# A change to a kernel

A Trainium2 kernel in raw Bass. Each change is traced through the code before it is run; then its result is given, and at the end why.

## The inputs

The reference program's inputs, by name, type and shape:

~~~text
L0_attn_hidden_states: float32 [4, 512, 512]
L0_attn_Wq: float32 [512, 2048]
L0_attn_Wk: float32 [512, 2048]
L0_attn_Wv: float32 [512, 2048]
L0_attn_Wo: float32 [2048, 512]
L0_attn_bo: float32 [512]
L0_ffn_gate_w: float32 [8, 512]
L0_ffn_gate_proj_w: float32 [8, 256, 512]
L0_ffn_up_proj_w: float32 [8, 256, 512]
L0_ffn_down_proj_w: float32 [8, 512, 256]
L0_c: float32 [4, 512]
L0_wmod: float32 [512, 3072]
L1_attn_W_in: float32 [1024, 512]
L1_attn_W_out: float32 [512, 1024]
L1_attn_A_theta: float32 [2, 512, 16]
L1_attn_B_real: float32 [2, 512, 16]
L1_attn_B_imag: float32 [2, 512, 16]
L1_attn_C_real: float32 [2, 512, 16]
L1_attn_C_imag: float32 [2, 512, 16]
L1_attn_norm_w: float32 [512]
L1_ffn_w_gate: float32 [512, 2048]
L1_ffn_w_up: float32 [512, 2048]
L1_ffn_w_down: float32 [2048, 512]
L1_c: float32 [4, 512]
L1_wmod: float32 [512, 3072]
~~~

## The kernel

This version passes the check below. Parts that the changes do not touch are left out, as marked.

~~~python
from contextlib import ExitStack
import concourse.bass as bass
from concourse import mybir
F32 = mybir.dt.float32
F32R = mybir.dt.float32r
BF16 = mybir.dt.bfloat16
I32 = mybir.dt.int32
U32 = mybir.dt.uint32
ALU = mybir.AluOpType
ACT = mybir.ActivationFunctionType
AX_X = mybir.AxisListType.X
P = 128
NB = 4
S = 512
H = 512
NT = S // P
NC = H // P
GA = 8
GE = 8
GD = 4
HD = 64
VW = 2 * HD + 2
# ... lines 23 to 26 left out
HI, LO = 0, 1
# ... lines 28 to 32 left out
BASE_B = NSA * GA
BASE_D = BASE_B + NSB * GE
def layernorms(stage, g, b):
    nxt = {"A": 1, "B": 2}.get(stage)
    if stage == "C":
        return (2, b + 2) if b < 2 else (3, b - 2)
    if isinstance(g, int) and g == 0 and b < 2:
        return {"A": 0, "B": 1, "D": 3}[stage], b + 2
    if nxt and isinstance(g, int) and g == 7 and b >= 2:
        return nxt, b - 2
    return None
# ... lines 44 to 54 stand in the diff
    if isinstance(g, int) and g == 0:
        return {"A": None, "B": ("A", GA - 1, 3), "C": ("B", GE - 1, 3), "D": None}[stage]
    return stage, g - 1, 3
def plan_ring():
    at, n = {("ln", 0, 0, 0): 0, ("ln", 0, 0, 1): 2, ("ln", 0, 1, 0): 4, ("ln", 0, 1, 1): 6}, 8
    for stage, groups in (("A", GA), ("B", GE), ("C", 1), ("D", GD)):
        for g in range(groups):
            for b in range(NB):
                tail, ln = tail_of(stage, g, b), layernorms(stage, g, b)
                parts = [("tail", *tail)] if tail else []
                if ln:
                    halves = [("ln", *ln, 0), ("ln", *ln, 1)]
                    parts = {"A": halves[:1] + parts + halves[1:], "B": halves[:1] + parts + halves[1:],
                             "C": parts + halves, "D": halves + parts}[stage]
                for part in parts:
                    at[part] = n
                    n += NT if part[0] == "tail" else NC // 2
                rt = routed(stage, g, b)
                if rt is not None:
                    at[("rt", rt)] = n
                    n += 1
    at[("tail", "D", GD - 1, 3)] = n
    return at
RING = plan_ring()
def ln_end(k, b):
    return RING[("ln", k, b, 1)] + NC // 2
def ring_at(stage, g, b):
# ... lines 82 to 84 left out
def ring_before(stage, g, b):
    tail = tail_of(stage, g, b)
# ... lines 87 to 108 left out
def build(nc, x_in, wa, wbe, wdn, winout, coef, cT, wmod0, wmod1, gwT, bo, norm_w, out, rows_d):
    with ExitStack() as ctx:
# ... lines 111 to 116 left out
        stage = sb("stage", [P, 2, 1024])
        tmp = sb("tmp", [P, 2, S])
        row = sb("row", [P, 2, H])
        xn = sb("xn", [P, NT, H])
        ident = sb("ident", [P, P])
# ... lines 122 to 124 left out
        kcoef = sb("kcoef", [P, 8])
        st6 = sb("st6", [P, NT, 6])
        mv = sb("mv", [P, NT, 2])
        ve = sb("ve", [P, NT])
        na = sb("na", [P, NT])
        rstd = sb("rstd", [P, NT])
# ... lines 131 to 142 left out
        def shared(makers):
            outs = []
            for maker in makers:
                with ExitStack() as part:
                    outs.append(maker(lambda name, shape, dt=F32: part.enter_context(
                        nc.sbuf_tensor(name, shape, dt))))
            return outs
# ... lines 150 to 156 stand in the diff
            return a("wm", [P, 4, NC * H]), a("cin", [P, 5, 8, DS])
        def over_a(a):
            return (a("kt", [P, 2, 2, 256], F32R), a("vt", [P, 2, 2, 2, VW], F32R), a("qt", [P, 2, 2, S], F32R),
                    a("ot", [P, 2, 2, S], F32R), a("kvb", [P, 2, 2, 2, P], F32R), a("rr", [P, 2, S]),
                    a("bor", [P, H]))
        def over_b(a):
            return (a("sg", [P, 2, S]), a("pr", [P, 2, S]), a("ab", [P, 2, 2, S], F32R),
                    a("Wd", [P, 2, 2, 512], F32R), a("crow", [P, 3, H]), a("sqj", [P, S], BF16),
# ... lines 165 to 167 left out
        ((wm, cin), (kt, vt, qt, ot, kvb, rr, bor), (sg, pr, ab, Wd, crow, sqj, ct),
         (hh, mx, fl, ad)) = shared([over_pro, over_a, over_b, over_d])
        hold3 = sb("hold3", [P, 9000])
        wkv = W1a[:, :].rearrange("p (s c n) -> p s c n", s=2, c=NC)
        wq = W1b[:, 0:2048].rearrange("p (s c n) -> p s c n", s=2, c=NC)
        wo = W1b[:, 2048:4096].rearrange("p (s c n) -> p s c n", s=2, c=2)
        gu = W2[:, :].rearrange("p (i s u c n) -> p i s u c n", i=2, s=2, u=2, c=NC)
        M = W1b[:, :].rearrange("p (s c n) -> p s c n", s=2, c=NC)
# ... lines 176 to 181 stand in the diff
        YB = [0, 1, 4, 5, 6, 7]
        x_in_s = [sem(f"x_loaded{b}") for b in range(NB)]
        small_loaded = sem("small_loaded")
        bo_loaded = sem("bo_loaded")
# ... lines 186 to 205 left out
        crow_full = [sem(f"crow_full{i}") for i in range(3)]
        ring_full = sem("ring_full")
        ring_read = sem("ring_read")
# ... lines 209 to 212 left out
        pq_mul = sem("pq_mul")
        pq_sum = sem("pq_sum")
        pq_add = sem("pq_added")
# ... lines 216 to 235 left out
        m_loaded = [sem(f"m_loaded{i}") for i in range(4)]
        m_scaled = sem("m_scaled")
# ... lines 238 to 245 left out
        y_read = sem("c_y_read")
        c_add = sem("c_x_added")
# ... lines 248 to 259 left out
        def _(sp):
# ... lines 261 to 269 left out
            def raw(n, j, src, size):
                if not (isinstance(n, int) and n < 2):
                    sp.wait_ge(split_done, n - 1)
                sp.dma_start(stage[:, j % 2, 0:size], src).then_inc(stage_full[j % 2], 16)
# ... lines 274 to 281 left out
            def pro():
# ... lines 283 to 293 left out
                sp.dma_start(rows_d.rearrange("k b n -> b k n"), prow[:, :, :]).then_inc(rows_stored, 16)
# ... lines 295 to 306 left out
            def m_load(n):
                if n >= 4:
                    sp.wait_ge(m_used, n - 3)
                else:
                    sp.wait_ge(pj_full, 6 * NB * GA)
                sp.dma_start(mstage[:, n % 4, :], winout[n % 8]).then_inc(m_loaded[n % 4], 16)
# ... lines 313 to 338 left out
            def store(b):
                sp.wait_ge(ring_done, RING[("tail", "D", GD - 1, b)] + NT)
# ... lines 341 to 348 left out
        def _(pe):
# ... lines 350 to 357 left out
            def ring_slot(n, par):
                if not (isinstance(n, int) and n < 2):
                    pe.wait_ge(ring_read, n - 1)
                return TAIL[par]
            def par_of(stage, g, b, t):
                base = RING[("tail", stage, g if isinstance(g, int) else 1, b)]
                return (base + t) % 2
            def ln_transposes(ln, half):
                if ln is None:
                    return
                k, b = ln
                if half == 0:
                    pe.wait_ge(xn_ready, ln_index(k, b) + 1)
                for i in range(2):
# ... lines 372 to 378 stand in the diff
            def router(b):
                n = RING[("rt", b)]
                need_h(1, b)
                pe.wait_ge(gw_ready, 1)
                o = ring_slot(n, n % 2)
                for t in range(NT):
                    for c in range(NC):
                        last = mm3(o[:, t * 8:(t + 1) * 8], hcol(c, b, t), lambda s, c=c: gw[:, s, c, :],
                                   c == 0, c == NC - 1)
                last.then_inc(ring_full, 1)
            def extras(stage_, g, b):
                rt = routed(stage_, g, b)
                if rt is not None:
                    router(rt)
            def pro():
                pe.wait_ge(silu_c, 1)
                cols, rows = COL_KIND, ROW_PART
                for n in range(12):
# ... lines 397 to 399 left out
                    if kind in cols:
                        k, sc = 2 * layer + cols[kind] // 2, cols[kind] % 2
                        o = bank[0 if k == 0 else 1]
                        for m in range(NC):
                            at = ((k % 4) * 2 + sc) * 16 + m * NB
                            for c in range(NC):
                                last = pe.matmul(o[:, at:at + NB], w[:, c, m * P:(m + 1) * P],
                                                 scT[:, layer, c, :], start=c == 0, stop=c == NC - 1)
                        last.then_inc(col_full, 1)
                    if (layer, kind) in rows:
# ... lines 410 to 412 left out
                        for c in range(NC):
                            last = pe.matmul(bank[6 + i % 2][0:NB, :], scT[:, layer, c, :], w[:, c, :],
                                             start=c == 0, stop=c == NC - 1)
                        last.then_inc(rowp_full, 1)
# ... lines 417 to 420 left out
            def tail_a(g, b, n0):
# ... lines 422 to 425 left out
                for t in range(NT):
                    o = ring_slot(n0 + t, par_of("A", g, b, t))
                    for c in range(2):
                        last = mm3(o[:, :], lambda h, c=c: ot[:, h, c, t * P:(t + 1) * P],
                                   lambda h, c=c: wo[:, h, c, :], c == 0, c == 1)
                    last.then_inc(ring_full, 1)
            def tails(stage_, g, b):
                tail = tail_of(stage_, g, b)
# ... lines 434 to 437 left out
            def step_a(g, b):
                s = g * NB + b
                first = isinstance(g, int) and g == 0
# ... lines 441 to 446 left out
                def accumulate(t):
# ... lines 448 to 450 left out
                    for pair in range(2):
                        last = mm3(bank[4][:, pair * VW:(pair + 1) * VW],
# ... lines 453 to 455 left out
                    last.then_inc(kvmm, 1)
                for t in range(NT):
                    if not (first and b == 0 and t < 2):
                        pe.wait_ge(pj_lo, s * 6 + (t - 1))
                    for c in range(NC):
                        last = mm3(bank[t % 2][:, :], hcol(c, b, t), lambda h, c=c: wkv[:, h, c, :],
                                   c == 0, c == NC - 1)
                    last.then_inc(pj_full, 1)
# ... lines 464 to 467 left out
                for pair in range(2):
                    pe.wait_ge(pj_lo, s * 6 + (3 + pair))
                    for c in range(NC):
                        last = mm3(bank[pair][:, :], lambda h, c=c: wq[:, h, c, pair * P:(pair + 1) * P],
                                   hrow(c, b), c == 0, c == NC - 1)
                    last.then_inc(pj_full, 1)
# ... lines 474 to 486 left out
            def tail_b(e, b, n0):
# ... lines 488 to 491 left out
                for t in range(NT):
                    o = ring_slot(n0 + t, par_of("B", e, b, t))
                    for i in range(2):
                        last = mm3(o[:, :], lambda h, i=i: ab[:, h, i, t * P:(t + 1) * P],
                                   lambda h, i=i: Wd[:, h, i, :], i == 0, i == 1)
                    last.then_inc(ring_full, 1)
            def step_b(e, b):
                s = e * NB + b
                first = isinstance(e, int) and e == 0
                if first:
                    need_h(1, b)
                for i in range(2):
                    if b == 0:
                        pe.wait_ge(split_done, e * NSB + (BASE_B + i + 1))
                    if first and b == 0:
                        pe.wait_ge(pj_lo, 6 * NB * GA)
                        pe.wait_ge(r_max, 2 * NB * GA)
                    else:
                        pe.wait_ge(b_p, s * 2 + (i - 1))
                    for u, o, full in ((0, bank[i], bg_full), (1, bank[4 + i], bu_full)):
                        for c in range(NC):
                            last = mm3(o[:, :], lambda h, c=c: gu[:, i, h, u, c, :], hrow(c, b),
                                       c == 0, c == NC - 1)
                        last.then_inc(full, 1)
# ... lines 516 to 520 left out
                if first:
                    for n in range(4 * b, 4 * b + 4):
                        half, ic = n // 8, n % 8
                        pe.wait_ge(m_scaled, n + 1)
                        if n == 0:
                            pe.wait_ge(o_lo, 2 * NB * GA)
                        if n == 8:
                            pe.wait_ge(m_lo, 2)
                        for j in range(2):
                            m = 2 * half + j
                            last = pe.matmul(bank[6 + j][:, :], mstage[:, n % 4, m * P:(m + 1) * P],
                                             mstage[:, n % 4, 512:1024], start=ic == 0, stop=ic == 7)
                        last.then_inc(m_used, 1)
            def step_c(b):
                need_h(2, b)
                if b == 0:
                    pe.wait_ge(m_lo, 4)
                    pe.wait_ge(b_p, 2 * NB * GE)
                tails("C", 0, b)
                for t in range(NT):
# ... lines 541 to 543 left out
                    for c in range(NC):
                        last = mm3(bank[YB[n % 6]][:, :], hcol(c, b, t), lambda h, c=c: M[:, h, c, :],
                                   c == 0, c == NC - 1)
                    last.then_inc(y_full, 1)
                for half in range(2):
                    ln_transposes(layernorms("C", 0, b), half)
            def tail_d(g, b, n0):
# ... lines 551 to 554 left out
                for t in range(NT):
                    o = ring_slot(n0 + t, par_of("D", g, b, t))
                    for r in range(4):
                        last = mm3(o[:, :], lambda h, r=r: ad[:, r, h, t * P:(t + 1) * P],
                                   lambda h, r=r: wdd[:, h, r, :], r == 0, r == 3)
                    last.then_inc(ring_full, 1)
            def step_d(g, b):
                s = g * NB + b
                first = isinstance(g, int) and g == 0
# ... lines 564 to 567 left out
                for r in range(4):
# ... lines 569 to 572 left out
                    for u, o, full in ((0, bank[r % 2], dg_full), (1, bank[4 + r % 2], du_full)):
                        for c in range(NC):
                            last = mm3(o[:, :], lambda h, c=c: gud[r // 2][:, r % 2, h, u, c, :], hrow(c, b),
                                       c == 0, c == NC - 1)
                        last.then_inc(full, 1)
                    if b == 0 and r in (1, 2):
                        ln_transposes(layernorms("D", g, b), r - 1)
                if b > 0:
                    ln_transposes(layernorms("D", g, b), 0)
                    ln_transposes(layernorms("D", g, b), 1)
                tails("D", g, b)
            def epi():
                tail_d(GD - 1, 3, RING[("tail", "D", GD - 1, 3)])
            walk(pe, pro, step_a, step_b, step_c, step_d, epi)
        @block.scalar
        def _(act):
            def load_row(stage_, g, b):
                kind = {"A": R_GA0, "B": R_GB0, "D": R_GB1}[stage_]
                if stage_ == "A" and isinstance(g, int) and g == 0:
                    if b == 0:
                        act.wait_ge(rows_stored, 16)
                    if b >= 2:
                        act.wait_ge(ring_read, RING[("tail", "A", 0, b - 2)] + NT)
                elif isinstance(g, int) and g == 0 and b < 2:
                    prev = {"B": ("A", GA - 1), "D": ("B", GE - 1)}[stage_]
                    act.wait_ge(ring_read, RING[("tail", *prev, b + 2)] + NT)
                elif b >= 2:
                    act.wait_ge(ring_read, ring_at(stage_, g, b - 2) + NT)
# ... lines 601 to 607 stand in the diff
                act.wait_ge(stage_full[j % 2], count)
                act.activation(dst, stage[:, j % 2, 0:size], ACT.Copy).then_inc(split_hi, 1)
            def split_a(g, j):
                dst = (W1a[:, 0:1024], W1a[:, 1024:2048], W1b[:, 0:1024], W1b[:, 2048:3072])[j]
                wsplit(g * 32 + 16 * (j // 2 + 1), j, dst, 1024)
            def split_b(e, j):
                dst = (W2[:, 0:1024], W2[:, 2048:3072], Wd[:, HI, 0, :], Wd[:, HI, 1, :])[j]
                wsplit(e * 32 + (8 * BASE_B + 16 * (j // 2 + 1)), j, dst, (1024, 1024, 512, 512)[j])
            def split_d(g, j):
                w = (W1a, W1a, W1b, W1b)[j] if j < 4 else None
                dst = w[:, (j % 2) * 2048:(j % 2) * 2048 + 1024] if j < 4 else \
                    W2[:, (j - 4) * 1024:(j - 3) * 1024]
                wsplit(g * 48 + (8 * BASE_D + 16 * (j // 2 + 1)), j, dst, 1024)
            def ln_out(ln, half):
                if ln is None:
                    return
                k, b = ln
                n0 = RING[("ln", k, b, half)]
                if k < 2:
                    act.wait_ge(col_done, (2, 8)[k])
                if n0 > 0:
                    act.wait_ge(ring_read, n0)
                for i in range(2):
                    n, c = n0 + i, 2 * half + i
                    act.wait_ge(ring_full, n + 1)
                    if n >= 2:
                        act.wait_ge(ring_done, n - 1)
                    act.activation(tmp[:, n % 2, :], TAIL[n % 2][:, :], ACT.Identity,
                                   scale=modc[:, k, 1, c, b:b + 1], bias=modc[:, k, 0, c, b:b + 1]) \
                        .then_inc(ring_read, 1)
                    act.wait_ge(ring_read, n + 1)
                    act.activation(hT[:, HI, c, b * S:(b + 1) * S], tmp[:, n % 2, :], ACT.Copy) \
# ... lines 640 to 643 left out
            def extras(stage_, g, b):
                rt = routed(stage_, g, b)
                if rt is not None:
# ... lines 647 to 661 left out
            def crows(which, b):
                if b > 0 and which < 2:
                    act.wait_ge(pq_sum, NT * b)
                elif b > 0:
# ... lines 666 to 676 stand in the diff
            def step_a(g, b):
                s = g * NB + b
                first = isinstance(g, int) and g == 0
                last = isinstance(g, int) and g == GA - 1
                load_row("A", g, b)
                for t in range(NT):
                    act.wait_ge(pj_full, s * 6 + (t + 1))
                    if not (first and b == 0 and t < 2):
                        act.wait_ge(kvmm, s * 4 + (t - 1))
                    act.activation(kt[:, t % 2, HI, :], bank[t % 2][:, 0:256], ACT.Relu)
                    act.activation(vt[:, t % 2, HI, :, 0:P],
                                   bank[t % 2][:, 256:512].rearrange("p (a n) -> p a n", a=2), ACT.Copy) \
                        .then_inc(pj_hi, 1)
                if b == 3 and not last:
                    split_a(g + 1, 0)
                    split_a(g + 1, 1)
                if tail_of("A", g, b):
                    out_hi(s, 0)
                    out_hi(s, 1)
                for pair in range(2):
                    act.wait_ge(pj_full, s * 6 + (5 + pair))
                    if pair == 0 and not (first and b == 0):
                        act.wait_ge(nn_full, s * 4)
                    act.activation(qt[:, HI, pair, :], bank[pair][:, :], ACT.Relu).then_inc(pj_hi, 1)
                ln = layernorms("A", g, b)
# ... lines 702 to 706 left out
                for lo in (0, HD):
                    q = slice(lo, lo + HD)
                    act.activation(kvb[q, HI, :, 0, q], kv[q, :, q], ACT.Copy)
                    ins = act.activation(kvb[q, HI, :, 1, q], kv[q, :, P:P + 1].to_broadcast([HD, 2, HD]), ACT.Copy)
                ins.then_inc(kvb_hi, 1)
                ln_out(ln, 1)
                if b == 3:
                    if last:
# ... lines 715 to 718 left out
                if b == 0 and not first:
                    act.wait_ge(ring_full, ring_before("A", g, b) + NT)
                    split_a(g, 3)
                extras("A", g, b)
            def step_b(e, b):
                s = e * NB + b
                first = isinstance(e, int) and e == 0
                load_row("B", e, b)
                if first and b == 0:
                    for pair in range(2):
                        out_hi(NB * GA, pair)
                    act.wait_ge(kvmm, NT * NB * GA)
                for i in range(2):
                    act.wait_ge(bg_full, s * 2 + (i + 1))
                    if not (first and b == 0):
                        act.wait_ge(b_p, s * 2 + (i - 1))
                    act.activation(sg[:, i, :], bank[i][:, :], ACT.Silu).then_inc(b_silu, 1)
# ... lines 736 to 742 stand in the diff
                    act.wait_ge(ring_full, ring_before("B", e, b) + NT)
                for i in range(2):
                    act.wait_ge(b_p, s * 2 + (i + 1))
                    act.activation(ab[:, HI, i, :], pr[:, i, :], ACT.Copy).then_inc(b_hi, 1)
# ... lines 747 to 750 left out
                extras("B", e, b)
                if first and b in (1, 3):
                    for j in range(2):
                        m = (b - 1) + j
# ... lines 755 to 761 stand in the diff
                    act.wait_ge(y_full, n + 1)
                    if t == 0 and b > 0:
                        act.wait_ge(y_read, NT * b)
                    if n > 0:
# ... lines 766 to 768 left out
                ln_out(layernorms("C", 0, b), 0)
                ln_out(layernorms("C", 0, b), 1)
# ... lines 771 to 774 left out
            def step_d(g, b):
                s = g * NB + b
                first = isinstance(g, int) and g == 0
                ln = layernorms("D", g, b)
                load_row("D", g, b)
                def absolute(r):
                    act.wait_ge(d_h, s * 4 + (r + 1))
                    if r == 0:
                        if ln:
                            act.wait_ge(ring_full, ln_end(*ln))
                        if not (first and b == 0):
# ... lines 786 to 791 left out
                for r in range(4):
                    act.wait_ge(dg_full, s * 4 + (r + 1))
                    if first and b == 0 and r == 0:
                        act.wait_ge(ring_done, RING[("tail", "B", GE - 1, 3)] + NT)
                    if not (first and b == 0):
# ... lines 797 to 810 left out
                if tail_of("D", g, b):
                    act.wait_ge(ring_full, ring_before("D", g, b) + NT)
                if first and b == 0:
                    act.wait_ge(c_add, NT * NB)
                for r in range(4):
# ... lines 816 to 821 stand in the diff
        @block.vector
        def _(dve):
            def link(ins, sem_, count):
# ... lines 825 to 830 left out
            def take(n, par, after_act=False):
                if after_act:
                    dve.wait_ge(ring_read, n)
                dve.wait_ge(ring_full, n + 1)
                if not (isinstance(n, int) and n < 2):
                    dve.wait_ge(ring_done, n - 1)
            def inv_sqrt():
                seq(dve.tensor_scalar(rstd[:, :].bitcast(I32), ve[:, :].bitcast(I32), -0.5, MAGIC,
                                      ALU.mult, ALU.add), "ln")
                for _ in range(3):
                    seq(dve.tensor_tensor(na[:, :], ve[:, :], rstd[:, :], ALU.mult), "ln")
                    seq(dve.scalar_tensor_tensor(out=na[:, :], in0=na[:, :], scalar=-0.5, in1=rstd[:, :],
                                                 op0=ALU.mult, op1=ALU.mult), "ln")
                    seq(dve.scalar_tensor_tensor(out=rstd[:, :], in0=na[:, :], scalar=1.5, in1=rstd[:, :],
                                                 op0=ALU.add, op1=ALU.mult), "ln")
            def ln_stats(k, b, tiles):
                if 0 in tiles:
                    if k == 0:
                        dve.wait_ge(x_in_s[b], 16)
                    elif k == 3:
                        dve.wait_ge(c_add, NT * (b + 1))
                    else:
                        prev = {1: ("A", GA - 1), 2: ("B", GE - 1)}[k]
                        dve.wait_ge(ring_done, RING[("tail", *prev, b)] + NT)
                for t in tiles:
                    last = dve.bn_stats(st6[:, t, :], x[:, b * NT + t, :])
                seq(last, "ln")
                for t in tiles:
                    last = dve.bn_aggr(mv[:, t, :], st6[:, t, :])
                seq(last, "ln")
            def ln_rstd():
                seq(dve.tensor_scalar(ve[:, :], mv[:, :, 1], EPS, None, ALU.add), "ln")
                inv_sqrt()
            def ln_apply(k, b):
# ... lines 865 to 888 stand in the diff
                dve.tensor_copy(tmp[:, n % 2, 0:NT * 8], TAIL[n % 2][:, 0:NT * 8]).then_inc(ring_read, 1)
                dve.wait_ge(ring_done, n + 1)
                seq(dve.tensor_reduce(m4[:, 0, :], lg[:, :, :], AX_X, ALU.max), "rt")
# ... lines 892 to 894 left out
                seq(dve.tensor_reduce(m4[:, 0, :], pe8[:, :, :], AX_X, ALU.add), "rt")
                seq(dve.reciprocal(m4[:, 1, :], m4[:, 0, :]), "rt")
                seq(dve.tensor_tensor(pe8[:, :, :], pe8[:, :, :], m4[:, 1, :].unsqueeze(2).to_broadcast([P, NT, 8]),
                                      ALU.mult), "rt")
# ... lines 899 to 904 left out
                seq(dve.tensor_tensor(m4[:, 0, :], v8[:, :, 0], v8[:, :, 1], ALU.add), "rt")
                seq(dve.reciprocal(m4[:, 1, :], m4[:, 0, :]), "rt")
                seq(dve.tensor_tensor(sel[:, 0, :, :], sel[:, 0, :, :], sel[:, 1, :, :], ALU.add), "rt")
                seq(dve.tensor_tensor(pe8[:, :, :], pe8[:, :, :], m4[:, 1, :].unsqueeze(2).to_broadcast([P, NT, 8]),
# ... lines 909 to 917 stand in the diff
            def pro():
                for e in range(8):
                    dve.memset(iota8[:, e:e + 1], float(e))
                dve.wait_ge(small_loaded, 32)
                for j, other in ((1, 3), (2, 4)):
                    seq(dve.scalar_tensor_tensor(out=cin[:, j, :, :], in0=cin[:, 0, :, :], scalar=0.0,
                                                 in1=cin[:, j, :, :], op0=ALU.mult, op1=ALU.add), "p")
                    seq(dve.tensor_tensor(cin[:, j, :, :], cin[:, j, :, :], cin[:, other, :, :], ALU.mult), "p")
                seq(dve.tensor_tensor(cin[:, 1, :, :], cin[:, 1, :, :], cin[:, 2, :, :], ALU.subtract), "p")
                seq(dve.tensor_reduce(kcoef[:, :], cin[:, 1, :, :], AX_X, ALU.add), "p")
# ... lines 928 to 930 left out
                def columns(n, k, sc):
# ... lines 932 to 934 left out
                    dve.tensor_scalar(modc[:, k, sc, :, :], src, float(sc), None, ALU.add).then_inc(col_done, 1)
# ... lines 936 to 941 left out
                def gate(v, dst, done=None):
                    seq(dve.tensor_scalar(ptmp[:, 1, :], v, 0.0, 2.0, ALU.is_ge, ALU.mult), "p")
# ... lines 944 to 981 left out
            def tail_evac(stage_, g, b, t):
                tail = tail_of(stage_, g, b) if stage_ != "end" else ("D", GD - 1, 3)
# ... lines 984 to 993 left out
                if ts == "B":
                    dve.scalar_tensor_tensor(out=tmp[:, par, :], in0=TAIL[par][:, :],
                                             scalar=rwe[:, tb * NT + t:tb * NT + t + 1], in1=row[:, tb % 2, :],
                                             op0=ALU.mult, op1=ALU.mult).then_inc(ring_read, 1)
                elif ts == "A" and isinstance(tg, int) and tg == GA - 1:
# ... lines 999 to 1002 left out
                    dve.tensor_tensor(tmp[:, par, :], tmp[:, par, :], row[:, tb % 2, :], ALU.mult) \
                        .then_inc(ring_read, 1)
                else:
                    dve.tensor_tensor(tmp[:, par, :], TAIL[par][:, :], row[:, tb % 2, :], ALU.mult) \
                        .then_inc(ring_read, 1)
# ... lines 1008 to 1019 left out
            def step_a(g, b):
# ... lines 1021 to 1048 left out
                for lo in (0, HD):
# ... lines 1050 to 1052 left out
                    last = dve.tensor_tensor(kvb[q, LO, :, 1, q], kv[q, :, P:P + 1].to_broadcast([HD, 2, HD]),
                                             kvb[q, HI, :, 1, q].bitcast(F32), ALU.subtract)
                last.then_inc(kvb_lo, 1)
# ... lines 1056 to 1067 left out
                late("A", g, b)
            def split_b(e, i):
# ... lines 1070 to 1072 left out
                dve.tensor_tensor(W2[:, i * 2048 + 1024:(i + 1) * 2048], stage[:, i, :],
                                  W2[:, i * 2048:i * 2048 + 1024].bitcast(F32), ALU.subtract) \
                    .then_inc(split_done, 1)
            def step_b(e, b):
                s = e * NB + b
                if isinstance(e, int) and e == 0 and b == 0:
                    invert(NB * GA, 1)
                    for part in (normalise, out_lo):
                        for pair in range(2):
                            part(NB * GA, pair)
                ln = layernorms("B", e, b)
                stats(ln, range(NT))
                for i in range(2):
# ... lines 1086 to 1089 left out
                    dve.tensor_tensor(pr[:, i, :], sg[:, i, :], bank[4 + i][:, :], ALU.mult).then_inc(b_p, 1)
                    if b == 3 and not (isinstance(e, int) and e == GE - 1):
                        split_b(e + 1, i)
                    if ln and i == 0:
# ... lines 1094 to 1104 stand in the diff
                        link(dve.tensor_copy(rwe[:, :], rw[:, :, bass.ds(e, 1)].rearrange("p t a -> p (t a)")),
                             rwe_done, e)
                for i in range(2):
                    dve.wait_ge(b_hi, s * 2 + (i + 1))
                    dve.tensor_tensor(ab[:, LO, i, :], pr[:, i, :], ab[:, HI, i, :].bitcast(F32),
                                      ALU.subtract).then_inc(b_lo, 1)
                late("B", e, b)
# ... lines 1112 to 1119 left out
            def step_c(b):
                for t in range(NT):
                    tail_evac("C", 0, b, t)
                ln = layernorms("C", 0, b)
# ... lines 1124 to 1126 left out
                seq(dve.tensor_scalar(ve[:, :], ssum[:, :], 1.0 / H, EPS_RMS, ALU.mult, ALU.add), "ln")
                inv_sqrt()
                dve.wait_ge(crow_full[2], 16 * (b + 1))
                for t in range(NT):
                    n = NT * b + t
                    if n >= 4:
                        dve.wait_ge(c_add, n - 3)
# ... lines 1134 to 1140 stand in the diff
                if ln and b == 0:
                    stats(ln, range(NT))
                    ln_apply(*ln)
                for r in range(4):
                    dve.wait_ge(du_full, s * 4 + (r + 1))
                    dve.wait_ge(d_silu, s * 4 + (r + 1))
                    dve.tensor_tensor(hh[:, r, :], hh[:, r, :], bank[4 + r % 2][:, :], ALU.mult).then_inc(d_h, 1)
# ... lines 1148 to 1195 left out
        def _(pool):
            def lo_part(dst, src, hi):
                return pool.tensor_tensor(dst, src, hi.bitcast(F32), ALU.subtract)
            def wsplit(n, j, lo, hi, size):
# ... lines 1200 to 1202 left out
                lo_part(lo, stage[:, j % 2, 0:size], hi).then_inc(split_done, 1)
# ... lines 1204 to 1210 left out
            def split_d(g, j):
# ... lines 1212 to 1215 left out
                else:
                    at = (j - 4) * 1024
                    wsplit(n, j, W2[:, 2048 + at:2048 + at + 1024], W2[:, at:at + 1024], 1024)
            def ln_out(ln, half):
                if ln is None:
                    return
                k, b = ln
                for i in range(2):
                    n, c = RING[("ln", k, b, half)] + i, 2 * half + i
# ... lines 1225 to 1237 stand in the diff
                    n = RING[("rt", rt)]
                    pool.wait_ge(ring_read, n + 1)
                    pool.tensor_copy(lg[:, :, :], tmp[:, n % 2, 0:NT * 8].rearrange("p (t e) -> p t e", t=NT)) \
                        .then_inc(ring_done, 1)
            def add_tail(tail, n0):
                ts, tg, tb = tail
                key = RING[("tail", ts, tg if isinstance(tg, int) else 1, tb)]
                for t in range(NT):
                    pool.wait_ge(ring_read, n0 + t + 1)
                    xt = x[:, tb * NT + t, :]
                    pool.tensor_tensor(xt, xt, tmp[:, (key + t) % 2, :], ALU.add).then_inc(ring_done, 1)
            def tails(stage_, g, b):
                tail = tail_of(stage_, g, b)
                if tail:
                    add_tail(tail, ring_before(stage_, g, b))
            def pro():
                pool.memset(ident[:, :], 0.0).then_inc(zeroed, 1)
                pool.wait_ge(zeroed, 1)
                pool.affine_select(out=ident[:, :], in_=ident[:, :], compare_op=ALU.not_equal, fill=1.0, base=0,
                                   pattern=[[-1, P]], channel_multiplier=1).then_inc(const_ready, 1)
                pool.dma_start(prow[:, R_R1, :], norm_w.partition_broadcast(NB)).then_inc(nw_loaded, 16)
# ... lines 1259 to 1271 left out
            def step_a(g, b):
                if b == 3 and not (isinstance(g, int) and g == GA - 1):
                    for j in range(3):
                        split_a(g + 1, j)
                ln = layernorms("A", g, b)
                ln_out(ln, 0)
                tails("A", g, b)
# ... lines 1279 to 1281 left out
                extras("A", g, b)
            def step_b(e, b):
                ln = layernorms("B", e, b)
                ln_out(ln, 0)
                tails("B", e, b)
                if b == 0:
# ... lines 1288 to 1294 stand in the diff
                ln = layernorms("C", 0, b)
                for t in range(NT):
                    n = NT * b + t
                    pool.wait_ge(y_read, n + 1)
                    xt = x[:, NT * b + t, :]
                    pool.tensor_tensor(xt, xt, yn[n % 4], ALU.add).then_inc(c_add, 1)
                ln_out(ln, 0)
# ... lines 1302 to 1308 stand in the diff
                    split_d(0, 2)
                    split_d(0, 3)
                if b == 3 and not (isinstance(g, int) and g == GD - 1):
                    for j in range(4):
                        split_d(g + 1, j)
                ln = layernorms("D", g, b)
# ... lines 1315 to 1323 left out
            def epi():
                add_tail(("D", GD - 1, 3), RING[("tail", "D", GD - 1, 3)])
# ... lines 1326 to 1367 left out
~~~

## The check

Each version is built for the chip and then run in the instruction-level simulator with its race detector on. The run must end, and the outputs must be finite and agree with the reference within bounds. A version can fail by a data race, a semaphore race, a deadlock, NaN or inf, wrong values, a read of memory that it has not written, or a refusal by the build. The simulator fills memory that was never written with NaN and refuses most reads of bytes that still belong to an earlier tile. The race detector takes semaphore waits and drains, with what follows from them, as order. Queue order serves between TensorE's matmuls and transposes, except in the row-tile case below; on another engine it does not order a compute instruction's write after an earlier compute instruction's read, whatever the distance. It also counts as data races, when nothing orders them, two engines on one PSUM bank and 32-partition quadrant, reads included; two matmuls from different row tiles of one tiling mode into one bank and quadrant; and two Pool instructions in which different Q7 cores both read or both write the same 16 partitions, the cores being counted from each operand's start partition. A wait on an engine's compute instruction covers its earlier compute instructions. Most reads of SBUF or PSUM bytes last written under another tensor's name are refused, padding included.

## Change 1, to the kernel above

~~~diff
--- before.py
+++ after.py
@@ -44,11 +44,11 @@
 def ln_index(k, b):
     return k * NB + b
 def routed(stage, g, b):
-    if stage == "A" and isinstance(g, int) and g == GA - 1 and b == 3:
-        return 0
-    if stage == "B" and isinstance(g, int) and g == 0 and b < 3:
-        return b + 1
-    return None
+    return b if stage == "B" and isinstance(g, int) and g == 0 else None
+def gated_in(stage, g, b):
+    if stage == "B" and isinstance(g, int) and g == GE - 1 and b >= 2:
+        return b - 2
+    return {1: 2, 3: 3}.get(b) if stage == "C" else None
 def tail_of(stage, g, b):
     if b > 0:
         return (stage, g, b - 1) if stage != "C" else None
@@ -150,7 +150,8 @@
         (W1a, mstage) = shared([lambda a: a("W1a", [P, 4096], F32R), lambda a: a("mstage", [P, 4, 1024])])
         hold1 = sb("hold1", [P, 4096])
         W1b = sb("W1b", [P, 4096], F32R)
-        (W2, (prow, ptmp)) = shared([lambda a: a("W2", [P, 4096], F32R),
+        (W2, xw, (prow, ptmp)) = shared([lambda a: a("W2", [P, 4096], F32R),
+                                     lambda a: a("xw", [P, 2, NT, H]),
                                      lambda a: (a("prow", [NB, 6, H]), a("ptmp", [NB, 2, H]))])
         hold2 = sb("hold2", [P, 4096])
         def over_pro(a):
@@ -176,6 +177,10 @@
         gud = [w[:, :].rearrange("p (r s u c n) -> p r s u c n", r=2, s=2, u=2, c=NC) for w in (W1a, W1b)]
         wdd = W2[:, :].rearrange("p (s r n) -> p s r n", s=2, r=4)
         yn = [ct[:, 0, :], ct[:, 1, :], sg[:, 0, :], sg[:, 1, :]]
+        def xn_of(k, b):
+            if k == 2 and b >= 2:
+                return xw[:, b - 2, :, :]
+            return xn
         ab4 = xn
         bank = [ctx.enter_context(nc.psum_tensor(f"bank{i}", [P, 512], F32)) for i in range(8)]
         TAIL = bank[2:4]
@@ -372,7 +377,7 @@
                     n, c = RING[("ln", k, b, half)] + i, 2 * half + i
                     o = ring_slot(n, n % 2)
                     for t in range(NT):
-                        last = pe.transpose(o[:, t * P:(t + 1) * P], xn[:, t, c * P:(c + 1) * P], ident[:, :])
+                        last = pe.transpose(o[:, t * P:(t + 1) * P], xn_of(k, b)[:, t, c * P:(c + 1) * P], ident[:, :])
                     last.then_inc(ring_full, 1)
             def need_h(k, b):
                 pe.wait_ge(ring_done, ln_end(k, b))
@@ -601,7 +606,7 @@
                 elif isinstance(g, int):
                     act.wait_ge(ring_read, RING[("tail", stage_, g - 1, b + 2)] + NT)
                 else:
-                    act.wait_ge(ring_read, g * (NB * NT) + (RING[("tail", stage_, 0, b + 2)] - NB * NT + NT))
+                    act.wait_ge(ring_read, g * (NB * NT) + (RING[("tail", stage_, 1, b + 2)] - 2 * NB * NT + NT))
                 act.dma_start(row[:, b % 2, :], rows_d[kind, b, :].partition_broadcast(P)) \
                     .then_inc(row_full[b % 2], 16)
             def wsplit(count, j, dst, size):
@@ -666,11 +671,13 @@
                     act.wait_ge(y_read, NT * b)
                 act.dma_start(crow[:, which, :], rows_d[R_P1 + which, b, :].partition_broadcast(P)) \
                     .then_inc(crow_full[which], 16)
-            def ln_c_rows(stage_, g, b):
-                ln = layernorms(stage_, g, b)
-                if ln and ln[0] == 2:
-                    crows(0, ln[1])
-                    crows(1, ln[1])
+            def gated_rows(stage_, g, b):
+                if stage_ == "B" and gated_in("B", g, b) is not None:
+                    crows(0, gated_in("B", g, b))
+                    crows(1, gated_in("B", g, b))
+                if stage_ == "C" and b in (0, 3):
+                    crows(0, 2 + b // 3)
+                    crows(1, 2 + b // 3)
             def out_hi(s, pair):
                 act.wait_ge(o_num, s * 2 + (pair - 1))
                 act.activation(ot[:, HI, pair, :], bank[6 + pair][:, :], ACT.Copy).then_inc(o_hi, 1)
@@ -736,7 +743,12 @@
                     if b == 3 and not (isinstance(e, int) and e == GE - 1):
                         act.wait_ge(bu_full, s * 2 + (i + 1))
                         split_b(e + 1, i)
-                ln_c_rows("B", e, b)
+                gated_rows("B", e, b)
+                if first:
+                    for n in range(4 * b, 4 * b + 4):
+                        act.wait_ge(m_loaded[n % 4], 16 * (n // 4 + 1))
+                        act.activation(mstage[:, n % 4, 512:1024], mstage[:, n % 4, 512:1024], ACT.Copy,
+                                       scale=kcoef[:, n % 8:n % 8 + 1]).then_inc(m_scaled, 1)
                 ln = layernorms("B", e, b)
                 ln_out(ln, 0)
                 if tail_of("B", e, b):
@@ -755,7 +767,7 @@
                         act.wait_ge(m_used, 8 * (m // 2 + 1))
                         act.activation(M[:, HI, m, :], bank[6 + j][:, :], ACT.Copy).then_inc(m_hi, 1)
             def step_c(b):
-                ln_c_rows("C", 0, b)
+                gated_rows("C", 0, b)
                 crows(2, b)
                 for t in range(NT):
                     n = NT * b + t
@@ -816,6 +828,8 @@
                     act.wait_ge(d_sp, s * NSP + (NSP - 3 + r))
                     act.activation(ad[:, r, HI, :], hh[:, r, :], ACT.Copy).then_inc(d_hi, 1)
                 if b == 0:
+                    if first:
+                        act.wait_ge(pq_add, NT * NB)
                     split_d(g, 4)
                     split_d(g, 5)
             walk(act, pro, step_a, step_b, step_c, step_d, lambda: None)
@@ -865,24 +879,22 @@
                 n = ln_index(k, b)
                 if n > 0:
                     dve.wait_ge(ring_full, ln_end((n - 1) // NB, (n - 1) % NB))
-                if k == 2 and b > 0:
-                    dve.wait_ge(pq_add, NT * b)
-                if k == 3 and b == 0:
-                    dve.wait_ge(pq_add, NT * NB)
-                for t in range(NT):
-                    last = dve.tensor_scalar(xn[:, t, :], x[:, b * NT + t, :], mv[:, t, 0:1], rstd[:, t:t + 1],
+                if (k, b) in ((2, 1), (3, 0)):
+                    dve.wait_ge(pq_add, NT * (b if b else 2))
+                for t in range(NT):
+                    last = dve.tensor_scalar(xn_of(k, b)[:, t, :], x[:, b * NT + t, :], mv[:, t, 0:1], rstd[:, t:t + 1],
                                              ALU.subtract, ALU.mult)
                 last.then_inc(xn_ready, 1)
-            def ln_gated(k, b):
-                if k == 2:
-                    dve.wait_ge(ring_full, ln_end(k, b))
-                    dve.wait_ge(crow_full[0], 16 * (b + 1))
-                    dve.wait_ge(crow_full[1], 16 * (b + 1))
-                    for t in range(NT):
-                        dve.tensor_tensor(xn[:, t, :], xn[:, t, :], crow[:, 0, :], ALU.mult).then_inc(pq_mul, 1)
-                    for t in range(NT):
-                        dve.wait_ge(pq_mul, NT * b + t + 1)
-                        dve.tensor_tensor(xn[:, t, :], xn[:, t, :], crow[:, 1, :], ALU.add).then_inc(pq_sum, 1)
+            def gated(b):
+                xg = xn_of(2, b)
+                dve.wait_ge(ring_full, ln_end(2, b))
+                dve.wait_ge(crow_full[0], 16 * (b + 1))
+                dve.wait_ge(crow_full[1], 16 * (b + 1))
+                for t in range(NT):
+                    dve.tensor_tensor(xg[:, t, :], xg[:, t, :], crow[:, 0, :], ALU.mult).then_inc(pq_mul, 1)
+                for t in range(NT):
+                    dve.wait_ge(pq_mul, NT * b + t + 1)
+                    dve.tensor_tensor(xg[:, t, :], xg[:, t, :], crow[:, 1, :], ALU.add).then_inc(pq_sum, 1)
             def router(b):
                 n = RING[("rt", b)]
                 take(n, n % 2, True)
@@ -909,9 +921,8 @@
                                       ALU.mult), "rt")
                 seq(dve.tensor_tensor(rw[:, b * NT:(b + 1) * NT, :], pe8[:, :, :], sel[:, 0, :, :], ALU.mult), "rt")
             def late(stage_, g, b):
-                ln = layernorms(stage_, g, b)
-                if ln:
-                    ln_gated(*ln)
+                if gated_in(stage_, g, b) is not None:
+                    gated(gated_in(stage_, g, b))
                 rt = routed(stage_, g, b)
                 if rt is not None:
                     router(rt)
@@ -1094,11 +1105,6 @@
                         ln_apply(*ln)
                 for t in range(NT):
                     tail_evac("B", e, b, t)
-                if isinstance(e, int) and e == 0:
-                    for n in range(4 * b, 4 * b + 4):
-                        dve.wait_ge(m_loaded[n % 4], 16 * (n // 4 + 1))
-                        dve.tensor_scalar(mstage[:, n % 4, 512:1024], mstage[:, n % 4, 512:1024],
-                                          kcoef[:, n % 8:n % 8 + 1], None, ALU.mult).then_inc(m_scaled, 1)
                 if b == 0:
                     if not (isinstance(e, int) and e == 0):
                         dve.wait_ge(ring_read, ring_before("B", e, b) + NT)
@@ -1134,7 +1140,8 @@
                     dve.scalar_tensor_tensor(out=yn[n % 4], in0=bank[YB[n % 6]][:, :],
                                              scalar=rstd[:, t:t + 1], in1=crow[:, 2, :], op0=ALU.mult,
                                              op1=ALU.mult).then_inc(y_read, 1)
-                ln_gated(*ln)
+                if gated_in("C", 0, b) is not None:
+                    gated(gated_in("C", 0, b))
             def step_d(g, b):
                 s = g * NB + b
                 ln = layernorms("D", g, b)
@@ -1225,13 +1232,12 @@
                     pool.wait_ge(h_hi, ln_index(k, b) * NC + c + 1)
                     hs = slice(b * S, (b + 1) * S)
                     lo_part(hT[:, LO, c, hs], tmp[:, n % 2, :], hT[:, HI, c, hs]).then_inc(ring_done, 1)
-            def gated_add(ln):
-                if ln and ln[0] == 2:
-                    b = ln[1]
+            def gated_add(b):
+                if b is not None:
                     for t in range(NT):
                         pool.wait_ge(pq_sum, NT * b + t + 1)
                         xt = x[:, b * NT + t, :]
-                        pool.tensor_tensor(xt, xt, xn[:, t, :], ALU.add).then_inc(pq_add, 1)
+                        pool.tensor_tensor(xt, xt, xn_of(2, b)[:, t, :], ALU.add).then_inc(pq_add, 1)
             def extras(stage_, g, b):
                 rt = routed(stage_, g, b)
                 if rt is not None:
@@ -1288,7 +1294,7 @@
                     split_b(e, 2)
                     split_b(e, 3)
                 ln_out(ln, 1)
-                gated_add(ln)
+                gated_add(gated_in("B", e, b))
                 extras("B", e, b)
             def step_c(b):
                 tails("C", 0, b)
@@ -1302,7 +1308,7 @@
                 ln_out(ln, 1)
                 if b < 2:
                     split_d(0, b)
-                gated_add(ln)
+                gated_add(gated_in("C", 0, b))
             def step_d(g, b):
                 s = g * NB + b
                 if isinstance(g, int) and g == 0 and b == 0:
~~~

### Trace

**Step 1: the hunks.**
- `routed` sends all four routers to B0 steps. `gated_in` places the gated add.
- `shared` gains `xw` [P, 2, 4, 512] on the bytes of `W2`.
- `xn_of(2, b>=2)` gives `xw[:, b-2]`. The PE transposes read it.
- `load_row` takes base group 1 instead of 0.
- `gated_rows` moves the crow loads.
- ACT scales `mstage` with `kcoef` and increments `m_scaled`. The DVE loop goes.
- ACT waits `pq_add` 16 before `split_d(0, 4)`.
- `ln_apply` waits `pq_add` only for (2,1) and (3,0).
- `gated(b)` replaces `ln_gated`. `late`, DVE `step_c` and Pool `gated_add` follow `gated_in`.

**Step 2: is the ring still counted alike?** `plan_ring` calls `routed`, so positions follow. Each B0 step ends with one slot: rt0 at b=0 through rt3 at b=3. Router b needs `need_h(1, b)`, which the same step already required. `take(n, n % 2, True)` waits `ring_read` n, so at b=0 it follows ACT's second half of ln (1,2). The tail of (B,0,b) is evacuated one step later, after `late` has run router b.

**Step 3: does `load_row` match?** Tail (B,0,2) lies in step B0,3, and rt3 follows it. So RING(B,1,2) = RING(B,0,2) + 4 + 1 + 12, a distance of 17. At g=1, b=0 the formula gives 16 + RING(B,1,2) - 32 + 4 = RING(B,0,2) + 5. The exact need is +4, so the wait also covers the reading of rt3. That read belongs to DVE in B0,3 and needs nothing from ACT in B1, so no cycle arises. At g=2 the value is RING(B,1,2) + 4, exact. For tail 3 the step is 16 from group 0 on. Dynamic parities use key 1, and 16 is even. The bodies of `ring_at` and `ring_before` are left out. The tails of B0,0 and B0,1 were already unevenly spaced before the change.

**Step 4: where does `rwe` for e=0 come from?** The printed `link(dve.tensor_copy(rwe...` is inside `if not (... e == 0)`. The e=0 copy is in left-out lines. The latest need for batch b is step b+1, after router b, so nothing printed contradicts it.

**Step 5: the mstage scaling on ACT.** For n=0, `m_load` waits `pj_full` 192, all of A's projections. ACT waits `m_loaded[0]` 16, scales in place and increments `m_scaled` to 1. PE waits `m_scaled` n+1 and then `m_used` rises. For n=4 (step b=1) the load waits `m_used` 1, from PE's end of B0,0, whose inputs n=0..3 ACT scaled in B0,0. For n=15 the load waits `m_used` 12, the end of B0,2. No trip needs work later in its own step. Where SP puts `m_load` among its weight loads is left out.

`kcoef` is written by DVE in `pro`. ACT has since waited on later DVE increments, such as `o_num` in `out_hi(NB * GA, pair)`, which cover it. The operand is a [P,1] SBUF scale on an ACTIVATE, and the Trainium skill's ScalarE page allows a per-partition pointer as scale. The next DMA into the slot waits `m_used`, after both ACT and PE.

**Step 6: who owns the bytes of `W2` while `xw` lives?** Ln (2,2) is applied in C0, and (2,3) in C1. The last `gu` reads are PE's in B7,3. DVE multiplies `bank[4 + i]` there, and its wait is in left-out lines 1086 to 1089; with that wait PE's reads precede. No `split_b` runs after e=7's own.

`W2` returns with `split_d(0, 4)`. ACT waits `pq_add` 16, incremented by Pool's last read of `xw`. Pool waited `pq_sum`, which follows DVE's read, and DVE waited `ring_full` for PE's transposes. Pool's low halves at 2048 and above follow ACT's high halves. Splits 4 and 5 rewrite all 4096 columns, so `wdd` reads nothing under the name `xw`.

**Step 7: `xn` with fewer waits.**
- (2,1) waits `pq_add` 4, so Pool has read batch 0.
- (2,2) and (2,3) write separate slots of `xw`, each once.
- (3,0) in C2 waits `pq_add` 4*2 = 8, so batch 1 is read.
- (3,1) and (3,2) have only transposes to wait for, through `ring_full`.

The dropped waits are therefore accounted for.

**Step 8: gated counts.** The order on DVE and Pool is 0 (B7,2), 1 (B7,3), 2 (C1), 3 (C3). `gated(2)` waits `crow_full` 48. ACT issues `crows(0, 2)` at C0 after `pq_sum` 8, which DVE reaches in B7,3. `crows(0, 3)` at C3 waits `pq_sum` 12, from DVE's C1. `gated(3)` waits 64. Pool adds batch 2 at C1 (`pq_sum` 9 to 12) and batch 3 at C3 (13 to 16). Every producer is in an earlier step or earlier in the same step, and there is no cycle.

**Step 9: may ln (3,b) read `x` before its gated add?** `ln_stats(3, b)` waits `c_add` 4*(b+1). For b=2, Pool's adds of C2 stand behind `gated_add(2)` of C1, so `c_add` 12 covers it. For b=3 it does not: in Pool's C3 the `c_add` loop comes before `gated_add(3)`, so `c_add` 16 can be met with batch 3 unfinished. The old `pq_add` 16 wait in (3,0) is gone.

Another chain is therefore needed before D0,1, where (3,3) stands. Pool's `split_d(0, 2)` and `(0, 3)` are in `step_d(0,0)`, behind `gated_add(3)`. PE's r=2 there reads `gud[1]`, which is `W1b`, filled by those splits. DVE's D0,0 loop has `dve.wait_ge(du_full, s * 4 + (r + 1))` up to r=3, before DVE enters D0,1. Given PE's `split_done` wait in the left-out lines around 564 to 572, the add is ordered first.

**Step 10: `crow` is now read later; does stage D overwrite it?** In words, `sg` 0, `pr` 1024, `ab` 2048, `Wd` 4096, `crow` 6144 to 7680. `hh` takes 0 to 2048, clear of `crow`. `ad` comes after `mx` and `fl`, whose sizes are left out, and may reach it. ACT writes `ad` after `absolute`, which waits `d_h` of D0,0. DVE increments `d_h` after `gated(3)` in its program, so those reads are covered. `c_add` alone would not have covered them.

**Step 11: forms.** `xw[:, b - 2, :, :]` is indexed `[:, t, :]` as a view. The tensor is fp32, as are `xn` and `ident`. `xw` needs 16384 bytes, equal to `W2` and `hold2`, so space does not grow. `first` is defined in ACT's `step_d`. Pool touches only SBUF.

**Step 12: weighing.** No fault is found in the printed lines. The riskiest new access is the read of `x` batch 3 by `ln_stats(3, 3)`. It is closed by `dve.wait_ge(du_full, s * 4 + (r + 1))` in D0,0 through the splits behind `gated_add(3)`. Next is `W2` over `xw`, closed by `act.wait_ge(pq_add, NT * NB)`. What remains open is SP's order around `m_load` (a hang) and the left-out e=0 `rwe` copy. The forecast is a pass.

Verdict before the run: it passes the check (chance of passing: 77 in 100).

### Result

The version failed with a data race.

~~~text
RaceCondition: Single-core race (core 0)
READ(x) without proper synchronization with prior op WRITE(x) which is Pool instruction #386, but this READ is only synchronized with Pool instructions through #382.
Prior Instruction I-11923 :  PL TensorTensor wait:S[pq_sum]>=9 out=[dt.float32@x_set+4096:[[8192, 128], [1, 512]]] in=[dt.float32@x_set+4096:[[8192, 128], [1, 512]], dt.float32@xw_set:[[4096, 128], [1, 512]]] op=AluOpType.add  update:S[pq_added]++1
Current Instruction I-11931 :  PL TensorTensor wait:S[c_y_read]>=9 out=[dt.float32@x_set+4096:[[8192, 128], [1, 512]]] in=[dt.float32@x_set+4096:[[8192, 128], [1, 512]], dt.float32@ct_set:[[1024, 128], [1, 512]]] op=AluOpType.add  update:S[c_x_added]++1
~~~

## Trying a fix

Both lines of the message are Pool additions on `x_set+4096`, which is tile 8, batch 2. The prior one, #386, is the first of `gated_add(2)` in C1 (`pq_sum` 9); the current one is the `c_add` loop's in C2 (`y_read` 9). Before `y_read` 9 DVE waits `c_add` n-3 = 5, Pool's first addition of C1, which precedes `gated_add(2)` there. Pool's waits on ACT in C1's `ln_out` likewise reach only #382. Queue order does not serve on Pool. The line `{1: 2, 3: 3}` in `gated_in` moved batch 2 from C0 to C1, out of reach of that `c_add` wait. The repair must put `pq_add` 9 to 12 before tiles 8 to 11. Pool itself is the place, since `n + 1` is each tile's exact count. Batch 3 is added after its loop, so it must not wait.

~~~diff
--- before.py
+++ after.py
@@ -1303,4 +1303,6 @@
                     n = NT * b + t
                     pool.wait_ge(y_read, n + 1)
+                    if b < 3:
+                        pool.wait_ge(pq_add, n + 1)
                     xt = x[:, NT * b + t, :]
                     pool.tensor_tensor(xt, xt, yn[n % 4], ALU.add).then_inc(c_add, 1)
~~~

Batches 0, 1 and 2 have their gated additions earlier in Pool's program, so `pq_add` n+1 is always reached and no deadlock arises. In C3 the reverse order is closed by `ln_out`: ACT waits `ring_done` for a low half behind Pool's `c_add` loop before the `ring_read` that Pool awaits. What remains is a second fault in stage D, above all `ln_stats(3, 3)`, which likely rests on a left-out `split_done` wait. A pass is expected. Chance of passing: 82 in 100.

The patched version passed the check.

The run confirms that the wait closes the race, and that the C3 order and the read by `ln_stats(3, 3)` need no further line under this check; it was not run on a chip. The patch cures the fault and keeps the change. For batches 0 and 1 the order already held, so `b < 3` is wider than needed. Tying #382 to `ln_out` rests partly on left-out split lines. One name in the try is wrong: in `ln_out` Pool awaits `h_hi`, not `ring_read`. The order in C3 runs through that wait, whose increment stands in left-out lines of ACT's `ln_out`.

## Why change 1 failed

The rule is the detector's: a Pool read after a Pool write needs a drain, or a wait chain from the increment of the write or of a later Pool compute instruction, since the message does not count queue order between the two adds.

Before the change at least two chains protected tile 8. The batch 2 add stood in C0, ahead of the C1 add that `c_add` 5 counts, and `ln_apply(2, 3)` waited `pq_add` 12. The change moved the add and dropped the wait.

Chip: unclear. The Trainium skill's GPSIMD page states the stale read for partitions that a different core wrote; here each core meets its own 16.

The trace in hindsight. Step 7 went wrong: "The dropped waits are therefore accounted for." It checked only reuse of `xn` and `xw`, though the wait for 12 at (2,3) also ordered Pool's own `x` writes before the y adds of C2. That wait could not simply stay, since `gated(2)` now follows `ln_apply(2, 3)` in DVE's C1. Putting `dve.wait_ge(c_add, n - 3)` beside the new place of `gated_add(2)` shows the gap. Batch 1 survives by the same count: `c_add` 1 comes after B7,3's gated add.

Step 8 counted increments and looked only for cycles. Step 9 noticed that in C3 the `c_add` loop precedes `gated_add(3)`, but asked only about DVE's read. That pair of Pool adds is ordered: `ln_out` of (3,1) stands between them, and ACT waits `ring_done` for a low half behind the loop. The patched version passes with no wait added there. Step 12 ranked a DVE read as the riskiest access and missed the Pool pair of C2.

To carry over. When a change removes a semaphore wait or moves an in-place add, list every later access to the destination, on the same Pool queue too, and find for each pair a wait chain from the increment of the first access or of a later compute instruction of its engine, or, where both are on one engine, a drain between them.
